# A change to a kernel

A Trainium2 kernel in raw Bass. Each change is traced through the code before it is run; then its result is given, and at the end why.

## The inputs

From the reference program:

~~~python
kernel_name = 'mk_perceiver_d1_seqx_r2_e246e9'
~~~

The reference program's inputs, by name, type and shape:

~~~text
x: float32 [8, 64, 512]
ctx_1024: float32 [8, 1601, 512]
L0_xattn_Wq: float32 [512, 512]
L0_xattn_bq: float32 [512]
L0_xattn_Wk: float32 [512, 512]
L0_xattn_bk: float32 [512]
L0_xattn_Wv: float32 [512, 512]
L0_xattn_bv: float32 [512]
L0_xattn_Wo: float32 [512, 512]
L0_xattn_bo: float32 [512]
L0_attn_Wk: float32 [512, 64]
L0_attn_Wv: float32 [512, 64]
L0_attn_Wq: float32 [8, 512, 64]
L0_attn_Wp: float32 [512, 512]
L0_attn_bp: float32 [512]
L0_ffn_rW: float32 [512, 8]
L0_ffn_rb: float32 [8]
L0_ffn_W1: float32 [8, 512, 2048]
L0_ffn_b1: float32 [8, 2048]
L0_ffn_W2: float32 [8, 2048, 512]
L0_ffn_b2: float32 [8, 512]
L0_ffn_sW1: float32 [2, 512, 2048]
L0_ffn_sb1: float32 [2, 2048]
L0_ffn_sW2: float32 [2, 2048, 512]
L0_ffn_sb2: float32 [2, 512]
~~~

## The kernel

This version passes the check below. Parts that the changes do not touch are left out, as marked.

~~~python
from contextlib import ExitStack
import concourse.bass as bass
from concourse import mybir
F32 = mybir.dt.float32
F32R = mybir.dt.float32r
BF16 = mybir.dt.bfloat16
U32 = mybir.dt.uint32
I32 = mybir.dt.int32
ALU = mybir.AluOpType
ACT = mybir.ActivationFunctionType
AX = mybir.AxisListType
P = 128
D = 512
NB = 8
# ... lines 15 to 20 left out
XSCALE = float(32) ** -0.5
ASCALE = float(512) ** -0.5
NE = 8
# ... lines 24 to 26 left out
NCH = PER * NB
VR = 3
NR = 8
NBLK = 15
NSH = 16
NSLOT = NCH + 2 * NSH + 1
ROUTE = NCH + 15
# ... lines 34 to 82 left out
def tile(slot, d):
    return next((t for t in range(4) if slot_of(t, d) == slot), None)
def norm(l, t):
    return t if l == 0 else 4 + 2 * t + l - 1
# ... lines 87 to 99 left out
def build(nc, x, ctx0, ctx1, ctx2, ctx3, ctx4, ctx5, wq, bq, wk, bk, wv, bv, wo, bo, ak, av, aq, ap_, abp, rw, rb,
# ... lines 101 to 103 left out
    with st:
        def sb(name, shape, dt=F32):
            return st.enter_context(nc.sbuf_tensor(name, shape, dt))
        bank = [st.enter_context(nc.psum_tensor(f"bank{i}", [P, 512], F32)) for i in range(4)]
        po = st.enter_context(nc.psum_tensor("po", [P, 2048], F32))
        bank += [po[:, 512 * i:512 * i + 512] for i in range(4)]
        ident = sb("ident", [P, P])
# ... lines 111 to 113 left out
        xres = sb("xres", [P, 4, D])
        xn = sb("xn", [P, 4, D])
        xT = sb("xT", [P, 4, D])
        stats = sb("stats", [P, 4, 6])
        mv = sb("mv", [P, 4, 2])
        sd = sb("sd", [P, 4])
        rstd = sb("rstd", [P, 4])
        bqt = sb("bqt", [P, 4])
        bqs = sb("bqs", [P, 4])
        bkt = sb("bkt", [P, 4])
        bvt = sb("bvt", [P, 4, 64])
        bot = sb("bot", [P, D])
        bpt = sb("bpt", [P, D])
# ... lines 127 to 133 stand in the diff
        identb = sb("identb", [P, P], BF16)
        b2t = sb("b2t", [10, D])
        akt = sb("akt", [P, 4, 128])
        avt = sb("avt", [P, 4, 128])
        xa = sb("xa", [P, D])
        xaT = sb("xaT", [P, 4, P])
        sm = sb("sm", [P, D])
# ... lines 141 to 144 left out
        Q2 = oT = xa
# ... lines 146 to 149 left out
        tidx = sb("tidx", [P, 4, 8], U32)
        tif = sb("tif", [P, 4, 8])
        pr = sb("pr", [P, 4, 4])
# ... lines 153 to 156 left out
        cnt = sb("cnt", [P, 8])
        nbk = sb("nbk", [P, 2, 8])
        ends = sb("ends", [P, 3, 8])
        base = sb("base", [P, 8])
# ... lines 161 to 173 stand in the diff
        wT = pT[0:10, :]
        b1r = K2[:, :, :].rearrange("p a k -> p (a k)")[:, 0:16 * NBLK].rearrange("p (k j) -> p k j", j=16)
        part1 = ExitStack()
        def sb1(name, shape, dt=F32):
            return part1.enter_context(nc.sbuf_tensor(name, shape, dt))
        wkh = sb1("wkh", [P, 4, D], F32R)
        wkl = sb1("wkl", [P, 4, D], F32R)
        wvh = sb1("wvh", [P, 4, D], F32R)
        wvl = sb1("wvl", [P, 4, D], F32R)
# ... lines 183 to 199 left out
        dacc = xn[:, :, :].rearrange("p (a c) n -> p a (c n)", a=2)
        cU = xT[:, 0, :].rearrange("p (a g q) -> p a g q", a=2, g=4)
        rden = xT[:, 1, 0:256]
        lows = xT[:, 1, 256:512].rearrange("p (g q) -> p g q", g=4)
        cT = xT[:, 2, :].rearrange("p (g q) -> p g q", g=4)
        ring = [sb(f"ring{i}", [P, 2048]) for i in range(3)]
        wsh = [sb("wsh0", [P, 2048], F32R)]
        wsl = [sb("wsl0", [P, 2048], F32R)]
        wsh.append(sb("wsh1", [P, 2048], F32R))
        wsl.append(sb("wsl1", [P, 2048], F32R))
# ... lines 210 to 218 stand in the diff
        ring += [sb(f"ring{i}", [P, 2048]) for i in range(5, 8)]
        xBh = sb("xBh", [P, 4, 256], F32R)
        xBl = sb("xBl", [P, 4, 256], F32R)
        xh, xl = (xAh, xBh), (xAl, xBl)
        hg = hr
        hTh = hh[:, :, :].rearrange("p a (b k) -> p (a b) k", b=4)
# ... lines 225 to 248 stand in the diff
        b1_in = [st.enter_context(nc.semaphore(f"b1_{k}_in")) for k in range(NBLK)]
        pj = [bank[0], bank[1]]
        uses = projections()
        use = {u: n for n, u in enumerate(uses)}
        scb = (bank[2], bank[3])
        three = ((0, 0), (0, 1), (1, 0))
        def unit_shared(s_, kind):
            return 2 * (s_ // 2) + kind
        def unit_routed(k, q, kind):
            return 32 + 8 * k + 4 * kind + q
        def unit_split(m):
            return m if m < 32 else unit_routed(*divmod(m - 32, 4), 1)
        def slot(n):
# ... lines 262 to 270 stand in the diff
            return bass.AP(tensor=va, offset=2 * D * (n % VR) + 32, ap=[[2 * D * VR, kn], [480, 2], [64, 8], [1, 32]])
        def v_read(n, kn):
            return pj[use["v", n] % 2][0:kn, :].rearrange("p (x e d) -> p e x d", x=8, e=2)
        def s_part(n, kn, l):
# ... lines 275 to 285 left out
        def sync(e):
            def load_ctx(i):
                n = width(i)
                e.dma_start(ctxt[:, 0:4 * n], ctxs[i % NPT][i // NPT]).then_inc(s["ctx_in"], 16)
            e.dma_start(wkt, wk).then_inc(s["wk_in"], 16)
            load_ctx(0)
            e.dma_start(bkt[:], bk).then_inc(s["bk_in"], 16)
            e.dma_start(xres[:], x).then_inc(s["x_in"], 16)
            e.dma_start(wvt[:], wv).then_inc(s["wv_in"], 16)
            e.dma_start(wqt[:], wq).then_inc(s["wq_in"], 16)
# ... lines 296 to 301 stand in the diff
            load_ctx(2)
            e.wait_ge(s["q_pe"], 4)
            e.dma_start(wot[:], wo).then_inc(s["wo_in"], 16)
            for n in range(NCH):
                for i in range(3, NPART):
                    if first(i - 2) - 2 == n:
                        e.wait_ge(s["cl_pool"], i - 1)
                        load_ctx(i)
                t = tile(n, 0)
                if t is not None:
                    e.wait_ge(s["wo_pe"], t + 1)
                    e.dma_start(wqt[:], aq).then_inc(s["aq_in"], 16)
                t = tile(n, 3)
                if t is not None:
                    e.wait_ge(s["q2_pe"], t + 1)
                    e.dma_start(wqt[:], ap_).then_inc(s["ap_in"], 16)
                t = tile(n, 11)
# ... lines 319 to 324 stand in the diff
                e.dma_start(ring[slot(n)][:], (w1, w2)[kind][8 + e_, q]).then_inc(ring_in[slot(n)], 16)
            def wait_slot(n):
                m = n - NR
                if m < 32:
                    e.wait_ge(s["wl_dve"], m + 1)
                else:
                    k, r = divmod(m - 32, 8)
                    kind, q = divmod(r, 4)
                    if kind == 0:
                        e.wait_ge(s["ru_pe"], 4 * k + q + 1)
                    else:
                        e.wait_ge(s["wl_dve"], 32 + 4 * k + q + 1)
            e.wait_ge(s["k_pe"], 4 * NPART)
            e.wait_ge(s["v_pe"], NCH)
            for n in range(3):
                load_shared(n)
            e.wait_ge(s["s_pe"], 2 * NCH)
            for n in range(3, 5):
                load_shared(n)
            e.wait_ge(s["p_pe"], NCH)
# ... lines 345 to 351 stand in the diff
                if n == 16:
                    e.wait_ge(s["q2_pe"], 4)
                    e.dma_start(wqt[:], ap_).then_inc(s["ap_in"], 16)
                wait_slot(n)
                load_shared(n)
            e.wait_ge(s["rt_dve"], RT_INT)
            blocks = e.value_load(kint[0:1, 15:16], min_val=0, max_val=NBLK)
            def load_block(k):
                ex = e.value_load(kint[0:1, k:k + 1], min_val=0, max_val=7)
                e.dma_start(b1r[:, k, :], b1[ex]).then_inc(b1_in[k], 16)
                for kind in (0, 1):
                    for q in range(4):
                        n = unit_routed(k, q, kind)
                        wait_slot(n)
                        e.dma_start(ring[slot(n)][:], (w1, w2)[kind][ex, q]).then_inc(ring_in[slot(n)], 16)
# ... lines 367 to 371 left out
            for t in range(4):
                e.wait_ge(s["sum_dve"], t + 1)
                e.dma_start(out[t], xres[:, t, :]).then_inc(s["out_in"], 16)
            e.wait_ge(s["out_in"], 64)
        def pool(e):
            e.memset(ident[:], 0.0).then_inc(s["const_pool"], 1)
            e.wait_ge(s["const_pool"], 1)
            e.affine_select(out=ident[:], in_=ident[:], compare_op=ALU.not_equal, fill=1.0, base=0,
                            pattern=[[-1, P]], channel_multiplier=1).then_inc(s["const_pool"], 1)
            e.wait_ge(s["const_pool"], 2)
            e.memset(mask[:], 0.0).then_inc(s["mask_pool"], 1)
            e.wait_ge(s["mask_pool"], 1)
            e.affine_select(out=mask[0:64, :], in_=mask[0:64, :], compare_op=ALU.is_ge, fill=-1e30, base=0,
                            pattern=[[-1, 64]], channel_multiplier=1).then_inc(s["mask_pool"], 1)
            e.wait_ge(s["mask_pool"], 2)
            e.affine_select(out=mask[64:128, :], in_=mask[64:128, :], compare_op=ALU.is_ge, fill=-1e30, base=0,
                            pattern=[[-1, 64]], channel_multiplier=1).then_inc(s["mask_pool"], 1)
            e.wait_ge(s["mask_pool"], 3)
            e.memset(ones[:], 1.0).then_inc(s["iota_pool"], 1)
            e.wait_ge(s["iota_pool"], 1)
            e.memset(tri[:], 1.0).then_inc(s["iota_pool"], 1)
            e.wait_ge(s["iota_pool"], 2)
            e.affine_select(out=tri[:], in_=tri[:], compare_op=ALU.is_ge, fill=0.0, base=-1, pattern=[[1, P]],
                            channel_multiplier=-1).then_inc(s["iota_pool"], 1)
            e.wait_ge(s["iota_pool"], 3)
            e.iota(iotai[:, 0:P], pattern=[[1, P]], base=0, channel_multiplier=0).then_inc(s["iota_pool"], 1)
            e.wait_ge(s["iota_pool"], 4)
# ... lines 399 to 404 stand in the diff
            e.wait_ge(s["qz_pool"], 2)
            e.memset(sel[:], 0.0).then_inc(s["sel_pool"], 1)
            for h in range(4):
                e.wait_ge(s["sel_pool"], h + 1)
                e.memset(sel[:, h, 32 * h:32 * h + 32], 1.0).then_inc(s["sel_pool"], 1)
            def context_lo(i):
                src, hi, lo = ctx_views(i)
                e.wait_ge(s["ch_act"], i + 1)
                e.tensor_tensor(lo, src, hi.bitcast(F32), ALU.subtract).then_inc(s["cl_pool"], 1)
            def sums(n):
                kn, w, y = chunk(n)[2], n % 2, (n // PER) % 2
                e.wait_ge(s["sl_dve"], n + 1)
                if n:
                    e.wait_ge(s["da_pool"], n)
                if n % PER == 0:
                    if n >= 2 * PER:
                        e.wait_ge(s["d_pe"], n // PER - 1)
                    else:
                        e.wait_ge(s["q_pe"], 4)
                    e.tensor_copy(dacc[0:kn, y, :], tt[0:kn, w, :]).then_inc(s["da_pool"], 1)
                else:
                    e.tensor_tensor(dacc[0:kn, y, :], dacc[0:kn, y, :], tt[0:kn, w, :],
                                    ALU.add).then_inc(s["da_pool"], 1)
            def biased(t):
                e.wait_ge(s["xa_dve"], 2 * t + 1)
                e.tensor_tensor(xres[:, t, :], xres[:, t, :], bpt[:], ALU.add).then_inc(s["bp_pool"], 1)
            e.memset(K2[:], 0.0).then_inc(s["k2_pool"], 1)
            context_lo(1)
            for n in range(NCH):
                for i in range(2, NPART):
                    if first(i - 1) - 2 == n:
                        context_lo(i)
                sums(n)
# ... lines 438 to 461 stand in the diff
                    e.matmul(dst[:, 0:P], identb[:], identb[:], start=True, stop=True, skip_group_check=True)
            def take(*what):
                u = use[what]
# ... lines 465 to 467 left out
            def keys(i, g):
# ... lines 469 to 471 left out
                if g == 0:
                    e.wait_ge(s["ch_act"], i + 1)
                    if i:
                        e.wait_ge(s["cl_pool"], i)
# ... lines 476 to 482 left out
                m.then_inc(s["k_pe"], 1)
# ... lines 484 to 645 left out
            def shared_down(s_):
                p, r = divmod(s_, NSH)
                un = unit_shared(s_, 1)
                if s_ % 2 == 0:
                    e.wait_ge(s["wl_dve"], un + 1)
                e.wait_ge(s["hd_dve"], 2 * s_ + 2)
                if s_ == 0:
                    e.wait_ge(s["out_dve"], 8 * NB)
                for i in range(2):
                    for t in range(2):
                        c0 = 256 * i + P * t
                        for k_, (h_, w_) in enumerate(((hh, wsh), (hh, wsl), (hl, wsh))):
                            m = e.matmul(bank[4 + 2 * p + t][:], h_[:, s_ % 4, c0:c0 + P],
                                         w_[un % 3][:, 512 * (2 * (s_ % 2) + i):512 * (2 * (s_ % 2) + i) + 512],
                                         start=(r == 0 and i == 0 and k_ == 0), stop=(r == NSH - 1 and i == 1 and k_ == 2))
                m.then_inc(s["dn_pe"], 1)
            def positions():
                e.wait_ge(s["rt_dve"], RT_SEL8)
                e.wait_ge(s["proj_read"], len(uses))
                for t in range(4):
                    for t_ in range(t + 1):
                        e.matmul(bank[0][:, 8 * t:8 * t + 8], (tri if t_ == t else ones)[:], sel8[:, t_, :],
                                 start=(t_ == 0), stop=(t_ == t))
                for t_ in range(4):
                    m = e.matmul(bank[0][:, 32:40], ones[:], sel8[:, t_, :], start=(t_ == 0), stop=(t_ == 3))
                m.then_inc(s["pos_pe"], 1)
            def turn_weights():
                e.wait_ge(s["rt_dve"], RT_W)
# ... lines 674 to 710 stand in the diff
                    output(tile(n, 0))
                if tile(n, 2) is not None:
                    turn_rows(tile(n, 2))
                if tile(n, 3) is not None:
                    self_queries(tile(n, 3))
                if tile(n, 4) is not None:
                    self_keys(tile(n, 4))
                if tile(n, 5) is not None:
                    self_scores(tile(n, 5))
                if tile(n, 8) is not None:
                    turn_attention(tile(n, 8))
                if tile(n, 9) is not None:
# ... lines 723 to 745 left out
                if NCH <= n < NCH + 2 * NSH:
                    shared_up(n - NCH)
                if n == ROUTE + 1:
# ... lines 749 to 757 stand in the diff
                e.wait_ge(s["y_dve"], t + 1)
                e.matmul(bank[4 + t][:], wT[:, P * t:P * t + P], b2t[:], start=True, stop=True, skip_group_check=True)
            e.wait_ge(s["rt_dve"], RT_INT)
            blocks = e.value_load(kint[0:1, 15:16], min_val=0, max_val=NBLK)
            def routed(k):
# ... lines 763 to 776 stand in the diff
                    for jj in range(4):
                        for c in range(4):
                            m = e.matmul(bank[q % 2][:, P * jj:P * jj + P],
# ... lines 780 to 785 stand in the diff
                    e.wait_ge(s["ge_act"], 2 * NSH)
                for q in range(4):
                    r_ = 32 + 4 * k + q
                    e.wait_ge(s["rh_dve"], 2 * (4 * k + q) + 2)
                    e.wait_ge(s["wl_dve"], r_ + 1)
                    for jj in range(4):
                        j = 4 * q + jj
                        for x_, (h_, w_) in enumerate(((hTh, wsh), (hTh, wsl), (hTl, wsh))):
# ... lines 794 to 807 stand in the diff
                routed(k)
            for k in range(NE, NBLK):
                with e.If(blocks > k):
                    routed(k)
            e.drain().then_inc(s["end_pe"], 1)
        def act(e):
            def context_hi(i):
                src, hi, lo = ctx_views(i)
                e.wait_ge(s["ctx_in"], 16 * (i + 1))
                if i == 0:
                    e.wait_ge(s["pad_dve"], 4)
                if i >= 2:
                    e.wait_ge(s["k_pe"], 4 * (i - 2) + 4)
                    e.wait_ge(s["v_pe"], first(i - 2) + chunks_of(i - 2))
                e.copy(hi, src).then_inc(s["ch_act"], 1)
            def keys_hi(i, g):
                u, n = i % 2, width(i)
                e.wait_ge(s["k_pe"], 4 * i + g + 1)
                if i == 0 and g == 0:
                    e.wait_ge(s["bk_in"], 16)
                if i >= 2 and g == 0:
                    e.wait_ge(s["s_pe"], 2 * (first(i - 2) + chunks_of(i - 2)))
# ... lines 830 to 901 left out
            for g in range(4):
                e.wait_ge(s["q_pe"], g + 1)
                e.activation(qc[:, g, :], bank[(6, 7, 2, 3)[g]][:], ACT.Identity, bias=bqs[:, g:g + 1],
                             scale=XSCALE).then_inc(s["q_act"], 1)
            for h in range(4):
                queries_hi(0, h)
            for n in range(NSLOT):
# ... lines 909 to 911 left out
                if n < NCH:
# ... lines 913 to 915 left out
                    for hb in range(2):
                        e.wait_ge(s["s_pe"], 2 * n + hb + 1)
                        e.activation(tt[0:kn, w, 512 * hb:512 * hb + 512], scb[hb][0:kn, :], ACT.Relu,
                                     scale=-1.0).then_inc(s["t_act"], 1)
# ... lines 920 to 938 left out
                for half in range(2):
                    t = tile(n, 5 + half)
                    if t is not None:
# ... lines 942 to 945 left out
                        m.then_inc(s["exp_act"], 1)
# ... lines 947 to 952 left out
                if NCH <= n < NCH + 2 * NSH:
# ... lines 954 to 958 left out
                    elif n - NCH + 2 < 32:
                        weights_hi(n - NCH + 2)
                if n == ROUTE:
                    e.wait_ge(s["rt_dve"], RT_DIFF)
                    e.activation(pr[:, :, 1], pr[:, :, 0], ACT.Exp).then_inc(s["gap_act"], 1)
# ... lines 964 to 972 stand in the diff
            def routed(k):
                y = k % 2
                for q in range(4):
# ... lines 976 to 979 left out
                    if n >= 2:
                        e.wait_ge(s["rh_dve"], 2 * (n - 2) + 2)
                    if q == 0:
                        e.wait_ge(b1_in[k], 16)
                    for jj in range(4):
                        j = 4 * q + jj
                        m = e.activation(hg[:, q % 2, P * jj:P * jj + P], bank[q % 2][:, P * jj:P * jj + P], ACT.Gelu,
                                         bias=b1r[:, k, j:j + 1])
# ... lines 988 to 1003 stand in the diff
                with e.If(blocks > k):
                    routed(k)
        def wait_weights(e, m):
# ... lines 1007 to 1013 left out
        def vector(e):
            def keys_lo(i, g):
                u, n = i % 2, width(i)
                e.wait_ge(s["kh_act"], 4 * i + g + 1)
                e.scalar_tensor_tensor(kl[:, u, g, 0:n], pj[use["k", i, g] % 2][:, 0:n], bkt[:, g:g + 1],
                                       kh[:, u, g, 0:n].bitcast(F32), ALU.add,
                                       ALU.subtract).then_inc(s["proj_read"], 1)
            def values_lo(n):
                kn = chunk(n)[2]
                e.wait_ge(s["vh_act"], n + 1)
                e.tensor_tensor(v_lo(n, kn), v_read(n, kn), v_hi(n, kn).bitcast(F32), ALU.subtract).then_inc(s["proj_read"], 1)
            def queries_lo(b, h):
                r = slice(32 * h, 32 * h + 32)
                e.wait_ge(s["qh_act"], 4 * b + h + 1)
                e.tensor_tensor(qbl[r, b % 2, :, 64 * h:64 * h + 64], qc[r, :, 64 * b:64 * b + 64],
                                qbh[r, b % 2, :, 64 * h:64 * h + 64].bitcast(F32),
                                ALU.subtract).then_inc(s["ql_dve"], 1)
            def weights(n, hb):
                kn, w, r = chunk(n)[2], n % 2, slice(512 * hb, 512 * hb + 512)
                e.wait_ge(s["ex_act"], n + 1)
                e.scalar_tensor_tensor(tt[0:kn, w, r], scb[hb][0:kn, :], 0.0, tt[0:kn, w, r], ALU.max,
                                       ALU.add).then_inc(s["f_dve"], 1)
            def weights_hi(n):
                kn = chunk(n)[2]
                e.wait_ge(s["f_dve"], 2 * n + 2)
                if n >= 2:
                    e.wait_ge(s["p_pe"], n - 1)
                e.tensor_copy(s_part(n, kn, 0), t_read(n, kn)).then_inc(s["sh_dve"], 1)
            def weights_lo(n):
                kn = chunk(n)[2]
                e.wait_ge(s["sh_dve"], n + 1)
                e.tensor_tensor(s_part(n, kn, 1), t_read(n, kn), s_part(n, kn, 0).bitcast(F32),
                                ALU.subtract).then_inc(s["sl_dve"], 1)
            def stats_of(l, t):
                e.bn_stats(stats[:, t, :], xres[:, t, :]).then_inc(s["bn_dve"], 1)
                e.wait_ge(s["bn_dve"], 2 * norm(l, t) + 1)
# ... lines 1050 to 1055 stand in the diff
                e.wait_ge(s["xt_pe"], t + 1)
                e.tensor_copy(xT[:, :, t * P:(t + 1) * P],
                              src[:].rearrange("p (c k) -> p c k", c=4)).then_inc(s["xt_dve"], 1)
            def rows_turned(t):
                e.wait_ge(s["xa_pe"], t + 1)
                e.tensor_copy(pT, pj[use["turn", t] % 2][:]).then_inc(s["proj_read"], 1)
            def self_queries(t):
                e.wait_ge(s["q2_pe"], t + 1)
                e.tensor_copy(Q2[:].rearrange("p (b h t) -> p b h t", b=2, h=4),
                              pj[use["q", t] % 2][:].rearrange("p (h b t) -> p b h t", b=2, h=4)).then_inc(s["proj_read"], 1)
            def self_keys(t):
                src = pj[use["kv", t] % 2]
                e.wait_ge(s["kv_pe"], t + 1)
                if t == 0:
                    e.wait_ge(s["k2_pool"], 1)
# ... lines 1071 to 1073 left out
            def masked(t):
                if t == 0:
                    e.wait_ge(s["mask_pool"], 3)
                e.wait_ge(s["s2_pe"], t + 1)
                e.scalar_tensor_tensor(smv, pj[use["sc", t] % 2][:].rearrange("p (a s) -> p a s", s=64), ASCALE,
                                       mask[:].unsqueeze(1).to_broadcast([P, 8, 64]), ALU.mult,
                                       ALU.add).then_inc(s["proj_read"], 1)
# ... lines 1081 to 1100 left out
            def self_output(t):
                e.wait_ge(s["pr_pe"], t + 1)
                e.wait_ge(s["bp_pool"], t + 1)
                e.tensor_tensor(xres[:, t, :], pj[use["pr", t] % 2][:], xres[:, t, :],
                                ALU.add).then_inc(s["proj_read"], 1)
            def third_turned(t):
                e.wait_ge(s["t3_pe"], t + 1)
                e.tensor_copy(pT, pj[use["t3", t] % 2][:]).then_inc(s["proj_read"], 1)
            def split_lo(t):
                c = slice(P * (t % 2), P * (t % 2) + P)
                e.wait_ge(s["xh_act"], t + 1)
                e.tensor_tensor(xl[t // 2][:, :, c], xaT[:], xh[t // 2][:, :, c].bitcast(F32),
                                ALU.subtract).then_inc(s["xl_dve"], 1)
            def gated(t):
                e.wait_ge(s["gate_pe"], t + 1)
                e.tensor_tensor(gates[:, t, :], pj[use["g", t] % 2][:, 0:8], rbt[:], ALU.add).then_inc(s["proj_read"], 1)
            def weights_split(m):
                e.wait_ge(s["wh_act"], m + 1)
                e.tensor_tensor(wsl[m % 3][:], ring[slot(unit_split(m))][:], wsh[m % 3][:].bitcast(F32),
                                ALU.subtract).then_inc(s["wl_dve"], 1)
            def hidden(s_):
                e.wait_ge(s["ge_act"], s_ + 1)
                if s_ >= 4:
                    e.wait_ge(s["dn_pe"], s_ - 3)
                elif s_ == 0:
                    e.wait_ge(s["p_pe"], NCH)
                e.tensor_copy(hh[:, s_ % 4, :], hr[:, s_ % 2, :]).then_inc(s["hd_dve"], 1)
                e.wait_ge(s["hd_dve"], 2 * s_ + 1)
                e.tensor_tensor(hl[:, s_ % 4, :], hr[:, s_ % 2, :], hh[:, s_ % 4, :].bitcast(F32),
# ... lines 1130 to 1136 stand in the diff
                y = b % 2
                if b >= 2:
                    e.wait_ge(s["cr_dve"], 12 * (b - 2) + 12)
                for h in range(4):
                    r = slice(32 * h, 32 * h + 32)
                    if part == 0:
                        e.wait_ge(s["out_act"], 4 * b + h + 1)
                        e.tensor_tensor(cU[r, y, :, :], gathered_rows(h, 0, False), lows[r, :, :],
                                        ALU.add).then_inc(s["out_dve"], 1)
                    else:
                        e.wait_ge(s["out_dve"], 8 * b + h + 1)
                        e.tensor_tensor(cU[r, y, :, :], gathered_rows(h, 1, False), cU[r, y, :, :],
                                        ALU.add).then_inc(s["out_dve"], 1)
            def denominators(b):
                e.wait_ge(s["d_pe"], b + 1)
# ... lines 1152 to 1154 left out
            def normalised(b, g):
# ... lines 1156 to 1161 left out
                if b >= 2:
                    e.wait_ge(s["wo_pe"], b // 2)
                e.tensor_tensor(cU[:, y, g, :], cU[:, y, g, :], rd, ALU.mult).then_inc(s["cr_dve"], 1)
                e.wait_ge(s["cr_dve"], 12 * b + 3 * g + 2)
                e.tensor_tensor(cT[:, g, 64 * y:64 * y + 64], cU[:, y, g, :], bvt[:, g, :],
                                ALU.add).then_inc(s["cr_dve"], 1)
            def output(t):
                e.wait_ge(s["wo_pe"], t + 1)
                e.tensor_tensor(xres[:, t, :], pj[use["w", t] % 2][:], xres[:, t, :],
                                ALU.add).then_inc(s["proj_read"], 1)
            for t_ in (cxh, cxl):
# ... lines 1173 to 1181 stand in the diff
            for c in range(2):
                e.wait_ge(s["wkh_act"], c + 1)
                e.tensor_tensor(wkl[:, 2 * c:2 * c + 2, :], wkt[:, 2 * c:2 * c + 2, :],
                                wkh[:, 2 * c:2 * c + 2, :].bitcast(F32), ALU.subtract).then_inc(s["wkl_dve"], 1)
            src, hi, lo = ctx_views(0)
            e.wait_ge(s["ch_act"], 1)
            e.tensor_tensor(lo, src, hi.bitcast(F32), ALU.subtract).then_inc(s["cl_dve"], 1)
            e.wait_ge(s["x_in"], 16)
# ... lines 1190 to 1197 left out
            e.tensor_tensor(wvl[:], wvt[:], wvh[:].bitcast(F32), ALU.subtract).then_inc(s["wvl_dve"], 1)
# ... lines 1199 to 1204 left out
            e.wait_ge(s["small_in"], 176)
# ... lines 1206 to 1211 left out
            def step(instruction):
                instruction.then_inc(s["rt_dve"], 1)
                count[0] += 1
                e.wait_ge(s["rt_dve"], count[0])
# ... lines 1216 to 1237 left out
            def block_starts():
                e.wait_ge(s["pos_pe"], 1)
# ... lines 1240 to 1245 left out
                for n_, d in enumerate((1, 2, 4)):
                    step(e.tensor_copy(ends[:, n_, 0:d], src[:, 0:d]))
                    step(e.tensor_tensor(ends[:, n_, d:8], src[:, d:8], src[:, 0:8 - d], ALU.add))
                    src = ends[:, n_, :]
                end = ends[:, 2, :]
                step(e.tensor_tensor(kcmp[:], kio[:], end.unsqueeze(1).to_broadcast([P, 15, 8]), ALU.is_ge))
                step(e.tensor_reduce(kexp[:, 0:15], kcmp[:], AX.X, ALU.add))
                step(e.tensor_scalar(kexp[:, 0:15], kexp[:, 0:15], 7.0, None, ALU.min))
                step(e.tensor_copy(kexp[:, 15:16], end[:, 7:8]))
                step(e.tensor_copy(kint[:], kexp[:]))
                step(e.tensor_tensor(base[:], end, nbk[:, 1, :], ALU.subtract))
                step(e.scalar_tensor_tensor(gsl[:], base[:].unsqueeze(1).to_broadcast([P, 4, 8]), 128.0,
# ... lines 1258 to 1294 stand in the diff
                    values_lo(n + 1)
                t = tile(n, 0)
                if t is not None:
                    if t == 0:
# ... lines 1299 to 1302 left out
                if tile(n, 1) is not None:
                    rows(1, tile(n, 1))
                if tile(n, 2) is not None:
                    rows_turned(tile(n, 2))
                if tile(n, 3) is not None:
# ... lines 1308 to 1350 left out
                if 0 < b < NB and h < 4:
# ... lines 1352 to 1354 left out
                if NCH <= n < NCH + 2 * NSH:
# ... lines 1356 to 1360 left out
                if n == ROUTE:
                    experts_chosen()
                if n == ROUTE + 1:
# ... lines 1364 to 1374 stand in the diff
            for t in range(2, 4):
                shared_sum(t)
            e.wait_ge(s["y_dve"], 4)
            blocks = e.value_load(kint[0:1, 15:16], min_val=0, max_val=NBLK)
            def routed(k):
                y = k % 2
                for q in range(4):
# ... lines 1382 to 1384 left out
                    e.wait_ge(s["rg_act"], n + 1)
                    if k:
                        e.wait_ge(s["rd_pe"], 4 * k)
                    hv = hg[:, q % 2, :].rearrange("p (j n) -> p j n", j=4)
                    e.tensor_copy(hTh[:, 4 * q:4 * q + 4, :], hv).then_inc(s["rh_dve"], 1)
# ... lines 1390 to 1404 stand in the diff
                with e.If(blocks > k):
                    routed(k)
            e.wait_ge(s["end_pe"], 1)
            for t in range(4):
                e.tensor_tensor(xres[:, t, :], bank[4 + t][:], xres[:, t, :], ALU.add).then_inc(s["sum_dve"], 1)
# ... lines 1410 to 1458 left out
~~~

## The check

Each version is built for the chip and then run in the instruction-level simulator with its race detector on. The run must end, and the outputs must be finite and agree with the reference within bounds. A version can fail by a data race, a semaphore race, a deadlock, NaN or inf, wrong values, a read of memory that it has not written, or a refusal by the build. The simulator fills memory that was never written with NaN and refuses most reads of bytes that still belong to an earlier tile.

## Change 1, to the kernel above

~~~diff
--- before.py
+++ after.py
@@ -127,7 +127,6 @@
         rbt = sb("rbt", [P, 8])
         rwt = sb("rwt", [P, 4, 8])
         b1s = sb("b1s", [P, 2, 16])
-        iota128 = sb("iota128", [P, P])
         kio = sb("kio", [P, 15, 8])
         tri = sb("tri", [P, P], BF16)
         ones = sb("ones", [P, P], BF16)
@@ -161,13 +160,15 @@
         gsl = sb("gsl", [P, 4, 8])
         gse = sb("gse", [P, 2, 4, 8])
         gs = sb("gs", [P, 2, 4])
-        gsk = sb("gsk", [P, 2, 2, 4])
+        gsi = sb("gsi", [P, 2, 4], U32)
+        pay = sb("pay", [P, 2, 4, 2])
+        zero = sb("zero", [P, 30])
+        toki = sb("toki", [P, 4], I32)
+        tab = sb("tab", [P, NBLK, 2])
+        tabi = sb("tabi", [P, NBLK], U32)
         kcmp = sb("kcmp", [P, 15, 8])
         kexp = sb("kexp", [P, 16])
         kint = sb("kint", [P, 16], I32)
-        wb = sb("wb", [P, 2, 4, 3], BF16)
-        wk_ = sb("wk_", [P, 3, 2, 4])
-        wcol = sb("wcol", [P, 2])
         xAh = sb("xAh", [P, 4, 256], F32R)
         xAl = sb("xAl", [P, 4, 256], F32R)
         iotai = xa[:, 0:256].bitcast(I32)
@@ -210,9 +211,9 @@
         ring += [sb(f"ring{i}", [P, 2048]) for i in range(3, 5)]
         hh = sb("hh", [P, 4, D], F32R)
         hl = sb("hl", [P, 4, D], F32R)
-        GT = sb("GT", [P, 2, 4, P], F32R)
-        G = sb("G", [P, 2, 4, P], BF16)
-        spare = sb("spare", [P, 840])
+        GT = sb("GT", [P, 2, D], F32R)
+        xr = sb("xr", [P, 2, D])
+        iota512 = sb("iota512", [P, D])
         hr = sb("hr", [P, 2, D])
         wsh.append(sb("wsh2", [P, 2048], F32R))
         wsl.append(sb("wsl2", [P, 2048], F32R))
@@ -225,24 +226,20 @@
         hTl = hl[:, :, :].rearrange("p a (b k) -> p (a b) k", b=4)
         yh = xAh[:, :, :].rearrange("p (a b) k -> p a (b k)", a=2)
         yl = xAl[:, :, :].rearrange("p (a b) k -> p a (b k)", a=2)
-        GA = xT[:, 0, :].rearrange("p (t k) -> p t k", t=4)
-        GB = xT[:, 1, :].rearrange("p (t k) -> p t k", t=4)
         xg = xT[:, 2:4, :].rearrange("p a (t k) -> p a t k", t=4)
-        xb0 = (bot[:].bitcast(BF16), bpt[:].bitcast(BF16))
-        xb12 = xn[:, :, :].bitcast(BF16)
-        xb = [[xb0[t // 2][:, D * (t % 2):D * (t % 2) + D] for t in range(4)],
-              [xb12[:, t, 0:D] for t in range(4)], [xb12[:, t, D:2 * D] for t in range(4)]]
-        rest = avt[:, :, :].rearrange("p c n -> p (c n)")
+        iotaw = xT[:, 0, :].bitcast(I32)
+        xrows = nc.dram_tensor("xrows", (4 * P, D), F32, kind="Internal").ap()
+        table = nc.dram_tensor("table", (NBLK * P, 2), F32, kind="Internal").ap()
         names = (
-            "wk_in wv_in wq_in wo_in aq_in ap_in x_in bk_in small_in ctx_in out_in "
-            "k_pe v_pe s_pe p_pe d_pe wo_pe xt_pe q_pe xa_pe q2_pe kv_pe s2_pe pt_pe o_pe pr_pe t3_pe gate_pe pos_pe wt_pe ga_pe gt_pe gc_pe "
+            "wk_in wv_in wq_in wo_in aq_in ap_in x_in bk_in small_in ctx_in rows_in zero_in table_in tab_in gather_in out_in "
+            "k_pe v_pe s_pe p_pe d_pe wo_pe xt_pe q_pe xa_pe q2_pe kv_pe s2_pe pt_pe o_pe pr_pe t3_pe gate_pe pos_pe wt_pe tg_pe "
             "hu_pe dn_pe ru_pe rd_pe sc_pe end_pe "
             "wkh_act wvh_act ch_act kh_act t_act vh_act ln_act ex_act qh_act out_act rstd_act xt_act q_act "
-            "exp_act xh_act gap_act wT_act ge_act wh_act gw_act rg_act yh_act "
+            "exp_act xh_act gap_act wT_act ge_act wh_act rg_act yh_act "
             "pad_dve eps_dve iota_dve idb_dve wkl_dve wvl_dve cl_dve bqs_dve xr_dve proj_read f_dve sh_dve sl_dve "
             "ql_dve out_dve cr_dve bn_dve xn_dve xa_dve xt_dve sm_dve nrm_dve xl_dve rt_dve hd_dve "
-            "wl_dve xg_dve wc_dve y_dve rh_dve yl_dve sum_dve "
-            "const_pool mask_pool iota_pool qz_pool sel_pool cl_pool da_pool k2_pool bp_pool xn_pool xb_pool"
+            "zero_dve wide_dve wl_dve xg_dve gt_dve y_dve rh_dve yl_dve sum_dve "
+            "const_pool mask_pool iota_pool qz_pool sel_pool cl_pool da_pool k2_pool bp_pool wide_pool"
         ).split()
         s = {n: st.enter_context(nc.semaphore(n)) for n in names}
         ring_in = [st.enter_context(nc.semaphore(f"ring{i}_in")) for i in range(NR)]
@@ -262,9 +259,7 @@
             return n % NR
         def ring_value(n):
             return 16 * (n // NR + 1)
-        RT_DIFF, RT_SEL8, RT_W, RT_INT, RT_POS, RT_ALL, RT_BLOCK = 9, 13, 20, 36, 38, 40, 12
-        def g_value(k):
-            return RT_ALL + RT_BLOCK * (k + 1)
+        RT_DIFF, RT_SEL8, RT_W, RT_INT, RT_POS, RT_PAY, RT_TAB = 9, 13, 20, 36, 38, 44, 45
         def v_hi(n, kn):
             return bass.AP(tensor=va, offset=2 * D * (n % VR), ap=[[2 * D * VR, kn], [544, 2], [64, 8], [1, 32]])
         def v_lo(n, kn):
@@ -296,6 +291,11 @@
             for dst, src in ((bqt[:], bq), (bvt[:], bv), (bot[:], bo), (bpt[:], abp), (rbt[:], rb), (rwt[:], rw),
                              (b1s[:, 0, :], b1[8]), (b1s[:, 1, :], b1[9]), (b2t[:], b2), (akt[:], ak), (avt[:], av)):
                 e.dma_start(dst, src).then_inc(s["small_in"], 16)
+            def store_rows(t):
+                e.wait_ge(s["xa_dve"], 2 * t + 2)
+                e.dma_start(xrows[P * t:P * t + P, :], xa[:]).then_inc(s["rows_in"], 16)
+            e.wait_ge(s["zero_dve"], 1)
+            e.dma_start(table.rearrange("(p k) c -> p (k c)", p=P), zero[:]).then_inc(s["zero_in"], 16)
             e.wait_ge(s["cl_dve"], 1)
             load_ctx(1)
             e.wait_ge(s["cl_pool"], 1)
@@ -319,6 +319,8 @@
                 if t is not None:
                     e.wait_ge(s["pr_pe"], t + 1)
                     e.dma_start(wot[:], wo).then_inc(s["wo_in"], 16)
+                if tile(n, 12) is not None:
+                    store_rows(tile(n, 12))
             def load_shared(n):
                 e_, r = divmod(n % 16, 8)
                 q, kind = divmod(r, 2)
@@ -345,7 +347,10 @@
             e.wait_ge(s["da_pool"], NCH)
             for n in range(5, 8):
                 load_shared(n)
+            store_rows(2)
             for n in range(8, 32):
+                if n == 23:
+                    store_rows(3)
                 if n == 13:
                     e.wait_ge(s["wo_pe"], 4)
                     e.dma_start(wqt[:], aq).then_inc(s["aq_in"], 16)
@@ -399,6 +404,8 @@
             e.iota(iotai[:, P:P + 120], pattern=[[1, 15], [0, 8]], base=0,
                    channel_multiplier=0).then_inc(s["iota_pool"], 1)
             e.wait_ge(s["iota_pool"], 5)
+            e.iota(toki[:], pattern=[[P, 4]], base=0, channel_multiplier=1).then_inc(s["iota_pool"], 1)
+            e.wait_ge(s["iota_pool"], 6)
             e.memset(qbh[:].bitcast(F32), 0.0).then_inc(s["qz_pool"], 1)
             e.wait_ge(s["qz_pool"], 1)
             e.memset(qbl[:].bitcast(F32), 0.0).then_inc(s["qz_pool"], 1)
@@ -438,24 +445,32 @@
                 t = tile(n, 3)
                 if t is not None and t < 3:
                     biased(t)
-            def split_rows(t):
-                e.wait_ge(s["rstd_act"], 2 * norm(2, t) + 2)
-                e.tensor_scalar(xn[:, t, :], xres[:, t, :], mv[:, t, 0:1], rstd[:, t:t + 1], ALU.subtract,
-                                ALU.mult).then_inc(s["xn_pool"], 1)
-                e.wait_ge(s["xn_pool"], t + 1)
-                e.tensor_copy(xb[0][t], xn[:, t, :]).then_inc(s["xb_pool"], 1)
-                e.wait_ge(s["xb_pool"], 4 * t + 1)
-                e.tensor_tensor(rest, xn[:, t, :], xb[0][t], ALU.subtract).then_inc(s["xb_pool"], 1)
-                e.wait_ge(s["xb_pool"], 4 * t + 2)
-                e.tensor_copy(xb[1][t], rest).then_inc(s["xb_pool"], 1)
-                e.wait_ge(s["xb_pool"], 4 * t + 3)
-                e.tensor_tensor(xb[2][t], rest, xb[1][t], ALU.subtract).then_inc(s["xb_pool"], 1)
-                e.wait_ge(s["xb_pool"], 4 * t + 4)
             biased(3)
-            e.wait_ge(s["d_pe"], NB)
-            e.wait_ge(s["kv_pe"], 4)
-            for t in range(4):
-                split_rows(t)
+            e.wait_ge(s["wo_pe"], 4)
+            e.iota(iotaw, pattern=[[1, D]], base=0, channel_multiplier=0).then_inc(s["wide_pool"], 1)
+            e.wait_ge(s["rt_dve"], RT_PAY)
+            e.wait_ge(s["zero_in"], 16)
+            for n_ in range(2):
+                for t in range(4):
+                    e.indirect_dma_start(table, bass.IndirectOffsetOnAxis(ap=gsi[:, n_, t:t + 1], axis=0),
+                                         pay[:, n_, t, :], None).then_inc(s["table_in"], 16)
+            e.wait_ge(s["table_in"], 128)
+            e.dma_start(tab[:], table.rearrange("(k p) c -> p k c", p=P)).then_inc(s["tab_in"], 16)
+            blocks = e.value_load(kint[0:1, 15:16], min_val=0, max_val=NBLK)
+            def fetch(k):
+                if k == 0:
+                    e.wait_ge(s["rt_dve"], RT_TAB)
+                    e.wait_ge(s["rows_in"], 64)
+                    e.wait_ge(s["pr_pe"], 4)
+                elif k >= 2:
+                    e.wait_ge(s["tg_pe"], k - 1)
+                e.indirect_dma_start(xr[:, k % 2, :], None, xrows,
+                                     bass.IndirectOffsetOnAxis(ap=tabi[:, k:k + 1], axis=0)).then_inc(s["gather_in"], 16)
+            for k in range(NE):
+                fetch(k)
+            for k in range(NE, NBLK):
+                with e.If(blocks > k):
+                    fetch(k)
         def pe(e):
             def warm(n, dst):
                 for _ in range(n):
@@ -674,37 +689,17 @@
                 for t in range(4):
                     m = e.transpose(bank[1][0:10, 128 * t:128 * t + 128], wts[:, t, :], ident[:])
                 m.then_inc(s["wt_pe"], 1)
-            def gather(k):
-                y = k % 2
-                e.wait_ge(s["rt_dve"], g_value(k))
+            def turn_fetched(k):
+                e.wait_ge(s["gather_in"], 16 * k + 16)
                 if k == 0:
-                    e.wait_ge(s["xb_pool"], 16)
                     e.wait_ge(s["wT_act"], 1)
                 elif k == 1:
-                    e.wait_ge(s["wc_dve"], 1)
+                    e.wait_ge(s["ge_act"], 2 * NSH)
                 else:
                     e.wait_ge(s["xg_dve"], k)
                 for c in range(4):
-                    for t in range(4):
-                        for s_ in range(3):
-                            m = e.matmul(bank[3 if k else 1][:, P * c:P * c + P], xb[s_][t][:, P * c:P * c + P], G[:, y, t, :],
-                                         start=(t == 0 and s_ == 0), stop=(t == 3 and s_ == 2))
-                m.then_inc(s["ga_pe"], 1)
-            def turn_gather(k):
-                y = k % 2
-                ba, bb = (bank[1], bank[1]) if k == 0 else (bank[1], bank[0])
-                if k == 0:
-                    e.wait_ge(s["xg_dve"], 1)
-                else:
-                    e.wait_ge(s["rg_act"], 4 * k)
-                for t in range(4):
-                    m = e.matmul(ba[:, P * t:P * t + P], G[:, y, t, :], identb[:], start=True, stop=True)
-                m.then_inc(s["gt_pe"], 1)
-                if k == 0:
-                    e.wait_ge(s["gw_act"], 1)
-                for t in range(4):
-                    m = e.matmul(bb[:, 0:3], G[:, y, t, :], wb[:, y, t, :], start=(t == 0), stop=(t == 3))
-                m.then_inc(s["gc_pe"], 1)
+                    m = e.transpose(bank[3 if k else 1][:, P * c:P * c + P], xr[:, k % 2, P * c:P * c + P], ident[:])
+                m.then_inc(s["tg_pe"], 1)
             for n in range(NSLOT):
                 early, late = key_groups(n)
                 if tile(n, 0) is not None:
@@ -749,9 +744,8 @@
                     positions()
                 if n == ROUTE + 3:
                     turn_weights()
-                if n == ROUTE + 6:
-                    gather(0)
-                    turn_gather(0)
+                if n == ROUTE + 11:
+                    turn_fetched(0)
                 if n > NCH:
                     shared_down(n - NCH - 1)
             for t in range(4):
@@ -763,14 +757,10 @@
                 y = k % 2
                 for q in range(4):
                     un = unit_routed(k, q, 0)
-                    if q >= 2:
+                    if 4 * k + q >= 2:
                         e.wait_ge(s["rg_act"], 4 * k + q - 1)
-                    elif k == 0:
-                        e.wait_ge(s["wc_dve"], 1)
-                    elif q == 0:
-                        e.wait_ge(s["wc_dve"], k + 1)
                     else:
-                        e.wait_ge(s["gw_act"], k + 1)
+                        e.wait_ge(s["rt_dve"], RT_POS)
                     e.wait_ge(ring_in[slot(un)], ring_value(un))
                     if q == 0:
                         e.wait_ge(s["xg_dve"], k + 1)
@@ -780,6 +770,8 @@
                                          ring[slot(un)][:, 512 * c + P * jj:512 * c + P * jj + P], xg[:, y, c, :],
                                          start=(c == 0), stop=(c == 3))
                     m.then_inc(s["ru_pe"], 1)
+                if k + 1 < NBLK:
+                    turn_fetched(k + 1)
                 if k:
                     e.wait_ge(s["yl_dve"], k)
                 else:
@@ -794,14 +786,11 @@
                             m = e.matmul(bank[2][:], h_[:, j, :], w_[r_ % 3][:, 512 * jj:512 * jj + 512],
                                          start=(j == 0 and x_ == 0), stop=(j == 15 and x_ == 2))
                     m.then_inc(s["rd_pe"], 1)
-                if k + 1 < NBLK:
-                    gather(k + 1)
-                    turn_gather(k + 1)
                 e.wait_ge(s["yl_dve"], k + 1)
-                e.wait_ge(s["gw_act"], k + 1)
+                e.wait_ge(s["gt_dve"], k + 1)
                 for t in range(4):
                     for x_, y_ in enumerate((yh, yl)):
-                        m = e.matmul(bank[4 + t][:], GT[:, y, t, :], y_[:, y, :], start=False, stop=True,
+                        m = e.matmul(bank[4 + t][:], GT[:, y, P * t:P * t + P], y_[:, y, :], start=False, stop=True,
                                      skip_group_check=True)
                 m.then_inc(s["sc_pe"], 1)
             for k in range(NE):
@@ -964,9 +953,6 @@
                 if n == ROUTE + 3:
                     e.wait_ge(s["wt_pe"], 1)
                     e.copy(wT, bank[1][0:10, :]).then_inc(s["wT_act"], 1)
-                if n == ROUTE + 6:
-                    e.wait_ge(s["gt_pe"], 1)
-                    e.copy(GT[:, 0, :, :], bank[1][:].rearrange("p (c k) -> p c k", c=4)).then_inc(s["gw_act"], 1)
             e.wait_ge(s["y_dve"], 4)
             e.wait_ge(s["rt_dve"], RT_INT)
             blocks = e.value_load(kint[0:1, 15:16], min_val=0, max_val=NBLK)
@@ -988,16 +974,11 @@
                     m.then_inc(s["rg_act"], 1)
                 weights_hi(32 + 4 * k + 3)
                 e.wait_ge(s["rd_pe"], 4 * k + 4)
-                e.wait_ge(s["wc_dve"], k + 1)
-                if k >= 2:
+                if k == 0:
+                    e.wait_ge(s["tab_in"], 16)
+                elif k >= 2:
                     e.wait_ge(s["sc_pe"], k - 1)
-                e.activation(yh[:, y, :], bank[2][:], ACT.Identity, scale=wcol[:, y:y + 1]).then_inc(s["yh_act"], 1)
-                if k + 1 < NBLK:
-                    e.wait_ge(s["gt_pe"], k + 2)
-                    if k >= 1:
-                        e.wait_ge(s["sc_pe"], k)
-                    e.copy(GT[:, 1 - y, :, :],
-                           bank[1][:].rearrange("p (c k) -> p c k", c=4)).then_inc(s["gw_act"], 1)
+                e.activation(yh[:, y, :], bank[2][:], ACT.Identity, scale=tab[:, k, 1:2]).then_inc(s["yh_act"], 1)
             for k in range(NE):
                 routed(k)
             for k in range(NE, NBLK):
@@ -1050,6 +1031,8 @@
                 e.bn_aggr(mv[:, t, :], stats[:, t, :]).then_inc(s["bn_dve"], 1)
             def rows(l, t):
                 e.wait_ge(s["rstd_act"], 2 * norm(l, t) + 2)
+                if l == 1 and t:
+                    e.wait_ge(s["rows_in"], 16 * t)
                 e.tensor_scalar(xa[:] if l else xn[:, t, :], xres[:, t, :], mv[:, t, 0:1], rstd[:, t:t + 1],
                                 ALU.subtract, ALU.mult).then_inc(s["xa_dve" if l else "xn_dve"], 1)
             def turned(t, src):
@@ -1130,7 +1113,6 @@
                                 ALU.subtract).then_inc(s["hd_dve"], 1)
             def shared_sum(t):
                 e.wait_ge(s["dn_pe"], NSH * (t // 2) + NSH)
-                e.wait_ge(s["xb_pool"], 4 * t + 4)
                 e.scalar_tensor_tensor(xres[:, t, :], bank[4 + t][:], 0.5, xres[:, t, :], ALU.mult,
                                        ALU.add).then_inc(s["y_dve"], 1)
             def batch_out(b, part):
@@ -1173,9 +1155,9 @@
                 for u in range(2):
                     e.memset(t_[:, u, :, 321:322].bitcast(F32), 0.0).then_inc(s["pad_dve"], 1)
             e.memset(epsb[:], EPS).then_inc(s["eps_dve"], 1)
-            e.wait_ge(s["iota_pool"], 5)
+            e.wait_ge(s["iota_pool"], 6)
             e.tensor_copy(iota8[:], iotai[:, 0:8]).then_inc(s["iota_dve"], 1)
-            e.tensor_copy(iota128[:], iotai[:, 0:P]).then_inc(s["iota_dve"], 1)
+            e.memset(zero[:], 0.0).then_inc(s["zero_dve"], 1)
             e.tensor_copy(kio[:], iotai[:, P:P + 120].rearrange("p (k e) -> p k e", e=8)).then_inc(s["iota_dve"], 1)
             e.wait_ge(s["const_pool"], 2)
             e.tensor_copy(identb[:], ident[:]).then_inc(s["idb_dve"], 1)
@@ -1258,37 +1240,29 @@
                                             bank[0][:, 0:32].rearrange("p (t e) -> p t e", t=4), ALU.mult, ALU.add))
                 step(e.tensor_tensor(gse[:], oh[:], gsl[:].unsqueeze(1).to_broadcast([P, 2, 4, 8]), ALU.mult))
                 step(e.tensor_reduce(gs[:], gse[:], AX.X, ALU.add))
-            def build_G(k):
+            def placed():
+                step(e.tensor_copy(gsi[:], gs[:]))
+                step(e.tensor_copy(pay[:, :, :, 0], toki[:].unsqueeze(1).to_broadcast([P, 2, 4])))
+                for n_ in range(2):
+                    step(e.tensor_copy(pay[:, n_, :, 1], pr[:, :, 2 + n_]))
+            def listed():
+                e.wait_ge(s["tab_in"], 16)
+                step(e.tensor_copy(tabi[:], tab[:, :, 0]))
+                e.wait_ge(s["wide_pool"], 1)
+                e.wait_ge(s["pr_pe"], 4)
+                e.tensor_copy(iota512[:], iotaw).then_inc(s["wide_dve"], 1)
+                e.wait_ge(s["wide_dve"], 1)
+            def selection(k):
+                if k >= 2:
+                    e.wait_ge(s["sc_pe"], k - 1)
+                e.tensor_scalar(GT[:, k % 2, :], iota512[:], tab[:, k, 0:1], None, ALU.is_equal).then_inc(s["gt_dve"], 1)
+            def fetched(k):
                 y = k % 2
-                if k >= 2:
-                    e.wait_ge(s["gc_pe"], k - 1)
-                step(e.tensor_scalar(gsk[:, y, :, :], gs[:], -128.0 * k, None, ALU.add))
-                io = iota128[:].unsqueeze(1).to_broadcast([P, 4, P])
-                for n_, X in ((0, GA), (1, GB)):
-                    step(e.tensor_tensor(X, io, gsk[:, y, n_, :].unsqueeze(2).to_broadcast([P, 4, P]), ALU.is_equal))
-                step(e.tensor_tensor(G[:, y, :, :], GA, GB, ALU.add))
-                a_, b_, c_ = wk_[:, 0, :, :], wk_[:, 1, :, :], wk_[:, 2, 0, :]
-                step(e.tensor_scalar(a_, gsk[:, y, :, :], 0.0, None, ALU.is_ge))
-                step(e.scalar_tensor_tensor(b_, gsk[:, y, :, :], 128.0, a_, ALU.is_lt, ALU.mult))
-                step(e.tensor_tensor(a_, b_, pr[:, :, 2:4].rearrange("p t n -> p n t"), ALU.mult))
-                step(e.tensor_tensor(c_, wk_[:, 0, 0, :], wk_[:, 0, 1, :], ALU.add))
-                step(e.tensor_copy(wb[:, y, :, 0], c_))
-                step(e.tensor_tensor(c_, c_, wb[:, y, :, 0], ALU.subtract))
-                step(e.tensor_copy(wb[:, y, :, 1], c_))
-                step(e.tensor_tensor(wb[:, y, :, 2], c_, wb[:, y, :, 1], ALU.subtract))
-            def gathered(k):
-                y = k % 2
-                e.wait_ge(s["ga_pe"], k + 1)
+                e.wait_ge(s["tg_pe"], k + 1)
                 if k >= 2:
                     e.wait_ge(s["ru_pe"], 4 * (k - 2) + 4)
-                e.tensor_copy(xg[:, y, :, :], bank[3 if k else 1][:].rearrange("p (c k) -> p c k", c=4)).then_inc(s["xg_dve"], 1)
-            def gate_column(k):
-                y = k % 2
-                bb = bank[0] if k else bank[1]
-                e.wait_ge(s["gc_pe"], k + 1)
-                if k >= 2:
-                    e.wait_ge(s["sc_pe"], k - 1)
-                e.tensor_reduce(wcol[:, y:y + 1], bb[:, 0:3], AX.X, ALU.add).then_inc(s["wc_dve"], 1)
+                e.tensor_copy(xg[:, y, :, :],
+                              bank[3 if k else 1][:].rearrange("p (c k) -> p c k", c=4)).then_inc(s["xg_dve"], 1)
             for n in range(NSLOT):
                 early, late = key_groups(n)
                 if 1 <= n < NCH - 1:
@@ -1364,11 +1338,13 @@
                     expert_weights()
                 if n == ROUTE + 2:
                     block_starts()
-                if n == ROUTE + 4:
-                    build_G(0)
-                if n == ROUTE + 6:
-                    gathered(0)
-                    gate_column(0)
+                if n == ROUTE + 3:
+                    placed()
+                if n == ROUTE + 8:
+                    listed()
+                    selection(0)
+                if n == ROUTE + 11:
+                    fetched(0)
                 if n == NCH + NSH + 2:
                     for t in range(2):
                         shared_sum(t)
@@ -1390,15 +1366,14 @@
                     e.wait_ge(s["rh_dve"], 2 * n + 1)
                     e.tensor_tensor(hTl[:, 4 * q:4 * q + 4, :], hv, hTh[:, 4 * q:4 * q + 4, :].bitcast(F32),
                                     ALU.subtract).then_inc(s["rh_dve"], 1)
-                    if q == 1 and k + 1 < NBLK:
-                        build_G(k + 1)
+                    if q == 0 and k + 1 < NBLK:
+                        selection(k + 1)
+                    if q == 3 and k + 1 < NBLK:
+                        fetched(k + 1)
                 weights_split(32 + 4 * k + 3)
                 e.wait_ge(s["yh_act"], k + 1)
-                e.scalar_tensor_tensor(yl[:, y, :], bank[2][:], wcol[:, y:y + 1], yh[:, y, :].bitcast(F32), ALU.mult,
+                e.scalar_tensor_tensor(yl[:, y, :], bank[2][:], tab[:, k, 1:2], yh[:, y, :].bitcast(F32), ALU.mult,
                                        ALU.subtract).then_inc(s["yl_dve"], 1)
-                if k + 1 < NBLK:
-                    gathered(k + 1)
-                    gate_column(k + 1)
             for k in range(NE):
                 routed(k)
             for k in range(NE, NBLK):
~~~

### Trace

1. The diff in order.
   - Names: `iota128`, `gsk`, `wb`, `wk_`, `wcol` go. `gsi`, `pay`, `zero`, `toki`, `tab`, `tabi` arrive.
   - `GT` becomes [P,2,512]. `G` and `spare` give way to `xr` and `iota512`. `GA`, `GB` and the `xb` views go; `iotaw` is a view of `xT[:,0,:]`. DRAM gains `xrows` and `table`.
   - Semaphores: `rows_in`, `zero_in`, `table_in`, `tab_in`, `gather_in`, `tg_pe`, `gt_dve`, `zero_dve`, `wide_dve`, `wide_pool` replace the G family.
   - Sync: zero store to `table`, plus `store_rows(t)`.
   - Pool: `toki` iota; `split_rows` goes; scatter, table load and `fetch(k)` come in.
   - PE: `turn_fetched(k)` replaces `gather`/`turn_gather` and moves ahead of the down matmuls; the `routed` waits change.
   - ACT: the `GT` copies go; the scale comes from `tab`.
   - DVE: `rows` waits on `rows_in`; `shared_sum` loses `xb_pool`; `placed`, `listed`, `selection`, `fetched` come in.

2. Space. `GT`+`G`+`spare` was 4096+2048+3360 = 9504 B per partition; `GT`+`xr`+`iota512` is 10240 B. The small tensors go from 728 B to 412 B. Net growth is about 420 B before padding. The total cannot be formed from the printed lines, and neither can which part1 tensors lie under `xr` and `iota512`. The `pr_pe` 4 waits guard their first writes.

3. Are the row stores safe against reuse of `xa`? `store_rows(t)` waits `xa_dve` 2t+2, which is rows(2,t). The next writer, rows(1,t+1), waits `rows_in` 16(t+1). For t=0 the store gives 16 and rows(1,1) needs 16; for t=2 the store gives 48 and rows(1,3) needs 48. Each store is complete before the next is eligible, so the shared count is unambiguous. For t=3, `fetch(0)` needs 64. Ordered.

4. Can the sync queue block itself there? Store 2 sits after loads 5..7, whose waits (`p_pe` NCH, `da_pool` NCH) concern cross attention, and rows(1,3) follows that. Store 3 sits at n=23; units before it feed the earlier shared slots, and the `aq`/`ap_` loads for the last tile are at 13 and 16, ahead of it. No cycle shows in the printed lines; the exact `slot_of` values are left out.

5. Table contents. `zero` is [P,30] and the destination view is 128 × (15·2), so shapes agree. Pool waits `zero_in` 16 before scattering. Step counts: `gs` is step 40, `gsi` 41, `pay[...,0]` 42, two weight copies 43 and 44, matching `RT_PAY` = 44; `tabi` is 45, matching `RT_TAB`. Eight scatters add 128 and the wait is for 128, so the total is required. `tri` is strictly upper, so positions start at 0 and slots are unique; the Trainium skill on DMA asks for unique indices within one indirect scatter, and that holds. Padding slots hold token 0 with weight 0: finite and harmless.

6. `iotaw` over `cU`: Pool waits `wo_pe` 4. `cU` feeds `cT`, which feeds those matmuls, so all reads of `cU` precede. DVE reads `iotaw` after `wide_pool` 1. Closed by `e.wait_ge(s["wide_pool"], 1)`.

7. Removed waits. `shared_sum` no longer waits `xb_pool`, but Pool's later reads of `xres` went with `split_rows`; rows(2,t) is a DVE read that preceded. `iota_dve` now has two increments instead of three; any waiter would be in omitted lines, so this is open.

8. PSUM banks. `turn_fetched(0)` writes bank 1 after `wT_act` 1. routed(0) q=0 uses bank 0 after `RT_POS` = 38, the step that reads bank 0 last, and waits `xg_dve` 1 before q=1 reuses bank 1. `turn_fetched(1)` uses bank 3 after `ge_act` 32, later ones after `xg_dve` k. No conflict found.

9. First trips of the loop. Pool: fetch(0) and fetch(1) go out, fetch(2) waits `tg_pe` 1, which `turn_fetched(0)` gives. `gather_in` reaches 16, 32, and so on. `turn_fetched(0)` at ROUTE+11 needs 16; routed(0) calls `turn_fetched(1)`, needing 32. DVE `fetched(1)` needs `tg_pe` 2. A middle trip: routed(3) calls `turn_fetched(4)`, needing 80, supplied by fetch(4), whose wait `tg_pe` 3 came from `turn_fetched(2)`. This runs.

10. The last unconditional trip. PE routed(7) runs always and has `if k + 1 < NBLK: turn_fetched(k + 1)`, a Python test against 15, so `turn_fetched(8)` is emitted unconditionally. It waits `gather_in` 16·8+16 = 144. Who supplies the ninth 16? Pool has eight plain fetches (128) and then `with e.If(blocks > k): fetch(k)` for k=8. With blocks = 8 it is skipped and PE waits for ever.

11. Does a larger `blocks` rescue it? Take blocks = 11. Fetches 0..10 run: `gather_in` ends at 176. PE runs routed(8), (9), (10) under the same condition. routed(10) calls `turn_fetched(11)`, waiting 192. fetch(11) needs blocks > 11, false. In general the last executed routed(b−1) asks for fetch(b), which runs only if blocks > b. The consumer looks one block ahead; the producer does not.

12. Only blocks = 15 escapes, since then `k + 1 < NBLK` is false at k=14. 4·128 tokens with two choices give 1024 assignments, so `blocks` is the sum of the ceilings over 128 for eight experts: between 8 and 15. Fifteen needs almost every expert to overrun a multiple of 128 by little; ordinary routing falls short of it. In the old code `build_G(k + 1)` and `gather(k + 1)` both stood in `routed(k)`, under the same condition, so the look-ahead was matched.

13. Consequence. PE stops in the last executed block before its down matmuls, so `rd_pe`, `sc_pe` and `end_pe` stay short. DVE `fetched(b)` waits `tg_pe` b+1 and never gets it, ACT waits `rd_pe`, and the output stores wait `sum_dve`. No other instruction increments `gather_in`.

14. Weighing. Table, rows and banks hold on the printed lines; part1 aliasing and any omitted `iota_dve` waiter remain unseen. The missing gather is met on every schedule whenever `blocks` < 15. The forecast is a hang, with PE waiting on `gather_in`.

Verdict before the run: it deadlocks (chance of passing: 4 in 100).

### Result

The version failed with a semaphore race.

~~~text
SemaphoreRace: PE (I-8095) waits for semaphore $114 gather_in >= 16, which can be met by Pool (I-17132) (incremented it to 16) and also by Pool (I-17135) (incremented it to 32): on hardware the wait may pass after either.
~~~

## Trying a fix

PE I-8095 waits for `gather_in` 16, which fits `turn_fetched(0)`. Pool I-17132 and I-17135 fit `fetch(0)` and `fetch(1)`: both are issued with no `tg_pe` wait, and each adds 16 to one semaphore. Their completions are unordered, so 16 may stand for either DMA's increments and need not mean that `xr[:, 0, :]` has landed. The change's single counter set this off. Only neighbouring fetches overlap: `fetch(k)` for k >= 2 waits `tg_pe` k-1, after `turn_fetched(k-2)`. One semaphore per half of `xr` therefore suffices, counting 16 * (k // 2) + 16, and keeps both halves in flight. Step 10 names a second slip, the missing fetch for the look-ahead turn. Pool must supply block 8 always and block k when `blocks > k - 1`.

~~~diff
--- before.py
+++ after.py
@@ -232,5 +232,5 @@
         table = nc.dram_tensor("table", (NBLK * P, 2), F32, kind="Internal").ap()
         names = (
-            "wk_in wv_in wq_in wo_in aq_in ap_in x_in bk_in small_in ctx_in rows_in zero_in table_in tab_in gather_in out_in "
+            "wk_in wv_in wq_in wo_in aq_in ap_in x_in bk_in small_in ctx_in rows_in zero_in table_in tab_in gather0_in gather1_in out_in "
             "k_pe v_pe s_pe p_pe d_pe wo_pe xt_pe q_pe xa_pe q2_pe kv_pe s2_pe pt_pe o_pe pr_pe t3_pe gate_pe pos_pe wt_pe tg_pe "
             "hu_pe dn_pe ru_pe rd_pe sc_pe end_pe "
@@ -466,9 +466,9 @@
                     e.wait_ge(s["tg_pe"], k - 1)
                 e.indirect_dma_start(xr[:, k % 2, :], None, xrows,
-                                     bass.IndirectOffsetOnAxis(ap=tabi[:, k:k + 1], axis=0)).then_inc(s["gather_in"], 16)
-            for k in range(NE):
+                                     bass.IndirectOffsetOnAxis(ap=tabi[:, k:k + 1], axis=0)).then_inc(s[f"gather{k % 2}_in"], 16)
+            for k in range(NE + 1):
                 fetch(k)
-            for k in range(NE, NBLK):
-                with e.If(blocks > k):
+            for k in range(NE + 1, NBLK):
+                with e.If(blocks > k - 1):
                     fetch(k)
         def pe(e):
@@ -691,5 +691,5 @@
                 m.then_inc(s["wt_pe"], 1)
             def turn_fetched(k):
-                e.wait_ge(s["gather_in"], 16 * k + 16)
+                e.wait_ge(s[f"gather{k % 2}_in"], 16 * (k // 2) + 16)
                 if k == 0:
                     e.wait_ge(s["wT_act"], 1)
~~~

The next fetch on either semaphore follows the transposes that followed its previous wait, so each count has one meaning. Every turn now has a fetch, including the one past the last executed block, whose table rows are zeros and give a valid token 0. One more semaphore is used and no SBUF. The run had already reached two gathers, which supports the table and row stores; the routed loop, left-out waits and aliased space remain the risk. Chance of passing: 84 in 100.

The patched version passed the check.

The run confirms that the message's fault is gone and that the program ends with right values; it was not run on a chip. The parity semaphores cure the race and keep two gathers in flight. The look-ahead hunk closes the hang of step 10 by reading, but neither hunk was run alone. The cost is one more semaphore and, when `blocks` is below 15, one gather whose rows feed no executed block.

## Why change 1 failed

The deciding rule is the message's, and the Trainium skill on DMA backs it: a gather's 16 are separate +1 writes from engines that finish independently, so with two gathers open a wait for 16 can be filled partly by the other one. A chip could therefore transpose `xr[:, 0, :]` before all its rows land, and so compute on stale rows. Before the change no DMA fed this place: `gather(k)` multiplied by `G` and waited for `rt_dve`, whose steps DVE completes one by one.

The second rule is that a consumer that looks one block ahead needs a producer that runs whenever that consumer does.

The trace in hindsight. Step 9 went wrong: "`gather_in` reaches 16, 32, and so on. `turn_fetched(0)` at ROUTE+11 needs 16". It took the values as reached in issue order, one gather at a time, and compared only counts. It even noted "fetch(0) and fetch(1) go out" with `tg_pe` first awaited at k=2. The later trips it passed have the same fault: `fetch(k + 1)` waits only for `tg_pe` k, which `turn_fetched(k - 1)` gives, so it can be in flight while `turn_fetched(k)` still waits for its count.

Step 3 had applied the right test to `rows_in`, where rows(1,t+1) must pass before the next store, and step 5 to `table_in`, where the total is awaited; neither test was carried to `gather_in`.

Steps 10 to 13 hold as code reading: with `blocks` below 15 the last executed `turn_fetched(k + 1)` has no gather. No run showed that hang, and the patched version removes its cause. Step 14 ranked it first, though the reported race concerns k=0, before any conditional block.

To carry over. When a double-buffered DMA load is added, ask for each wait below the final total whether the next load on the same semaphore is ordered after that wait, or after the completion of the loads that the wait counts. If it is ordered after neither, the count does not show which load has landed.
